# A change to a kernel

A Trainium2 kernel in raw Bass. Each change is traced through the code before it is run; then its result is given, and at the end why.

## The inputs

The reference program's inputs, by name, type and shape:

~~~text
x: float32 [6250, 128]
src: int32 [100000]
dst: int32 [100000]
edge_type_4: int32 [100000]
edge_type_64: int32 [100000]
edge_weight1: float32 [100000, 1]
L0_gnn_W1: float32 [4, 256, 128]
L0_gnn_b1: float32 [4, 128]
L0_gnn_W2: float32 [4, 128, 128]
L0_gnn_b2: float32 [4, 128]
L0_gnn_attn_w: float32 [4, 256]
L0_gnn_attn_b: float32 [4]
L0_gnn_w_ih: float32 [384, 128]
L0_gnn_w_hh: float32 [384, 128]
L0_gnn_b_ih: float32 [384]
L0_gnn_b_hh: float32 [384]
L0_gnn_ln_gamma: float32 [128]
L0_gnn_ln_beta: float32 [128]
L1_gnn_high_atts: float32 [1, 128]
L1_gnn_diff_atts: float32 [1, 128]
L2_gnn_weight: float32 [8, 128, 128]
L2_gnn_w_comp: float32 [64, 8]
L2_gnn_h_bias: float32 [128]
L2_gnn_loop_weight: float32 [128, 128]
L3_gnn_W1: float32 [128, 128]
L3_gnn_b1: float32 [128]
L3_gnn_W2: float32 [128, 128]
L3_gnn_b2: float32 [128]
L3_gnn_W3: float32 [128, 128]
L3_gnn_b3: float32 [128]
~~~

## The kernel

This version passes the check below. Parts that the changes do not touch are left out, as marked.

~~~python
import numpy as np
import concourse.bass as bass
from concourse import mybir
from contextlib import ExitStack
F32 = mybir.dt.float32
BF16 = mybir.dt.bfloat16
I32 = mybir.dt.int32
ALU = mybir.AluOpType
ACT = mybir.ActivationFunctionType
AX = mybir.AxisListType.X
ds = bass.ds
P = 128
N, E, H = 6250, 100000, 128
TYPES, RELS, BASES = 4, 64, 8
EPS = 1e-5
ALPHA = 0.5
LOWEST = -1e30
NW = -(-N // P) + 1
NP = NW * P
LASTW, LASTN = N // P, N % P
EC = -(-E // P)
LAST_EC = E - (P - 1) * EC
# ... lines 23 to 28 stand in the diff
GROUPS = TILES // G
TP = TILES + STEP
SLOTS = P * TILES
DT = -(-EC // G) * G
DG = DT // G
SLOTS_D = P * DT
assert EC + NW - 1 <= TILES
BUCKETS = TYPES * NW
REAL = TYPES * (NW - 1)
CHUNK = REAL // 2
VG = -(-(EC + REAL - 1) // G)
VT = VG * G
COLS = 4
BATCH = 4
KG = -(-EC // COLS)
PF, SF = 6, 2
# ... lines 45 to 51 stand in the diff
BY_ROWS = 3
EARLIER = BY_ROWS * (-(-EC // (COLS * BATCH)))
EARLY = EARLIER + 24
BY_TAKEN, BY_STEP, BY_GRU = 3, 4, 12
MANY = 4 * P
CHUNKS = [(w, min(w + 8, NW)) for w in range(0, NW, 8)]
FOURS = [(w, min(w + 4, NW)) for w in range(0, NW, 4)]
QH, QB = KG // 2, 28
QR = 3 * QB
WCOLS = 16
WCHUNKS = -(-EC // WCOLS)
BLOCKS = KG // QB
assert QH * 2 == KG and BLOCKS * QB == KG and QR <= P and QH <= P
FIELD_CHUNKS = 7
FIELD_ROWS = DT // FIELD_CHUNKS
FIELDS = (F_KEY, F_SRCT, F_REL, F_WEIGHT)
HALF = TILES // 2
assert FIELD_ROWS * FIELD_CHUNKS == DT and FIELD_ROWS <= P
REG_DVE, REG_PE, REG_SP = 32, 64, 96
PLACES, NEEDED, FREED = DG + VG, DG + VG + TILES, DG + VG + TILES + GROUPS
def bcast_mid(ap, n):
    return ap.unsqueeze(1).to_broadcast([ap.shape[0], n, ap.shape[1]])
def bcast_last(ap, n):
    return ap.unsqueeze(2).to_broadcast([ap.shape[0], ap.shape[1], n])
class Scope:
    def __init__(self, nc, name):
        self.nc, self.name, self.ctx, self.work, self.sems = nc, name, ExitStack(), ExitStack(), []
    def __enter__(self):
        self.ctx.__enter__()
        return self
    def __exit__(self, *a):
        self.work.close()
        if self.sems and a[0] is None:
            with self.nc.Block() as block:
                @block.sync
                def _(sp):
                    for semaphore in self.sems:
                        sp.sem_clear(semaphore)
        return self.ctx.__exit__(*a)
    def sb(self, name, shape, dt=F32):
        return self.ctx.enter_context(self.nc.sbuf_tensor(f"{self.name}_{name}", shape, dt))
    def ps(self, name, shape, dt=F32):
        return self.ctx.enter_context(self.nc.psum_tensor(f"{self.name}_{name}", shape, dt))
    def sem(self, name):
        self.sems.append(self.ctx.enter_context(self.nc.semaphore(f"{self.name}_{name}")))
        return self.sems[-1]
    def block(self):
        return self.work.enter_context(self.nc.Block())
def chained(engine, semaphore):
    count = [0]
    def link(instruction):
        count[0] += 1
        instruction.then_inc(semaphore, 1)
        engine.wait_ge(semaphore, count[0])
    return link
def wait(engine, semaphore, value):
    if not isinstance(value, int) or value > 0:
        engine.wait_ge(semaphore, value)
def for_windows(engine, body):
    for z in range(2):
        body(z, z, True)
    with engine.Fori(1, NW // 2) as i:
        for z in range(2):
            body(2 * i + z, z, False)
def for_groups(engine, stages, ring=R, groups=GROUPS):
    lags = [lag for lag, _ in stages]
    iters = groups // ring
    def step(k, i, r):
        for lag, stage in stages:
            g = k - lag
            if not isinstance(g, int) or 0 <= g < groups:
                stage(g, (r - lag) % ring, i + (r - lag) // ring)
    for k in range(min(0, *lags, 0), ring):
        step(k, k // ring, k % ring)
    with engine.Fori(1, iters - 1) as i:
        for r in range(ring):
            step(ring * i + r, i, r)
    for k in range(ring * (iters - 1), groups + max(lags)):
        step(k, k // ring, k % ring)
def each_group(stages, groups, ring):
    lags = [lag for lag, _ in stages]
    for k in range(min(lags), groups + max(lags)):
        for lag, stage in stages:
            if 0 <= k - lag < groups:
                stage(k - lag, (k - lag) % ring)
def gather_groups(pool, ring, freed, gathered, parts, groups=GROUPS):
    for g in range(groups):
        slot = g % ring
        wait(pool, freed, g - ring + 1)
        for j in range(G):
            for rows, table, slots, field in parts:
                index = slots[:, G * g + j, field:field + 1].bitcast(I32)
                pool.indirect_dma_start(out=rows[:, slot, j, :], out_offset=None, in_=table[:, :],
                                        in_offset=bass.IndirectOffsetOnAxis(ap=index, axis=0)).then_inc(gathered[slot], 16)
def scatter_by_source(pool, K, D, first, last):
    for c in range(first, last):
        pool.indirect_dma_start(out=D["slots_s"][:, :], out_offset=bass.IndirectOffsetOnAxis(ap=K["row_s"][:, c:c + 1], axis=0),
                                in_=K["pays"][:, c, :], in_offset=None).then_inc(K["scattered"][2 + c % 2], 16)
def flat(ap):
    return ap.rearrange("p a f -> p (a f)")
def bring_windows(pool, q, parts):
    def bring(w, z, first):
        wait(pool, q["turned"], w - 1)
        pool.sem_inc(q["turns"], 1)
        for whole, staged in parts:
            last = pool.tensor_copy(staged[:, z, :], flat(whole[:, ds(w, 1), :]))
        last.then_inc(q["brought"], 1)
    for_windows(pool, bring)
def for_steps(engine, stages):
    for_groups(engine, stages, 2, NW)
def norm_vector(v, link, q, X, Y, tmp, st, n, relu=True):
    link(v.tensor_reduce(st[:, 0, :], X[:, :, :], AX, ALU.add))
    link(v.tensor_scalar(st[:, 0, :], st[:, 0, :], 1.0 / H, None, ALU.mult))
    v.tensor_tensor(Y[:, :, :], X[:, :, :], bcast_last(st[:, 0, :], H), ALU.subtract).then_inc(q["centred"], 1)
    v.wait_ge(q["squared"], 2 * n + 1)
    link(v.tensor_reduce(st[:, 1, :], tmp[:, :, :], AX, ALU.add))
    v.tensor_scalar(st[:, 1, :], st[:, 1, :], 1.0 / H, EPS, ALU.mult, ALU.add).then_inc(q["centred"], 1)
    v.wait_ge(q["squared"], 2 * n + 2)
    link(v.reciprocal(st[:, 1, :], st[:, 2, :]))
    link(v.tensor_tensor(Y[:, :, :], Y[:, :, :], bcast_last(st[:, 1, :], H), ALU.mult))
    if relu:
        link(v.tensor_scalar(Y[:, :, :], Y[:, :, :], 0.0, None, ALU.max))
def norm_scalar(act, q, Y, tmp, st, n):
    act.wait_ge(q["centred"], 2 * n + 1)
    act.activation(tmp[:, :, :], Y[:, :, :], ACT.Square).then_inc(q["squared"], 1)
    act.wait_ge(q["centred"], 2 * n + 2)
    act.activation(st[:, 2, :], st[:, 1, :], ACT.Sqrt).then_inc(q["squared"], 1)
def load_nodes(sp, X, x, loaded):
    sp.dma_start(X[:, 0:LASTW, :], x[0:LASTW * P, :].rearrange("(w p) h -> p w h", p=P)).then_inc(loaded, 16)
    sp.dma_start(X[0:LASTN, LASTW, :], x[LASTW * P:N, :]).then_inc(loaded, 16)
class Ranking:
    def __init__(self, s, K, name, n, ring, bucket, slot, psum, count_bank, total, base_banks, together, place, numbers=None, by_window=False):
        self.K, self.n, self.ring, self.bucket, self.slot, self.psum = K, n, ring, bucket, slot, psum
        self.count_bank, self.total, self.base_banks, self.together = count_bank, total, base_banks, together
        self.per = 512 // n if n > 128 else COLS
        self.numbers, self.counting, self.counting_hots = numbers, 1 if by_window else KG, 0 if by_window else KG
        self.counts = place(2 * n)[0:QH, :].rearrange("p (h n) -> p h n", h=2)
        self.whole = place(n)[0:QR, :].bitcast(I32)
        self.pieces = place(BLOCKS * n // 2)[0:QR, :].bitcast(BF16).rearrange("p (b n) -> p b n", b=BLOCKS)
        self.own = place(2 * COLS * n).rearrange("p (z c) -> p z c", z=2) if together else None
        self.hot, self.used, self.counted, self.totalled, self.firsts, self.based, self.pieced, self.ranked, self.owned, self.picked = (
# ... lines 193 to 195 left out
    def hot_of(self, i, j, count=1):
        return self.ring[:, i % 4, j * self.n:(j + count) * self.n]
# ... lines 198 to 238 left out
    def slots(self, pe, k):
# ... lines 240 to 257 left out
    def pick(self, v, k, rows):
# ... lines 259 to 273 left out
        if k % BATCH == BATCH - 1 or k == KG - 1:
            v.wait_ge(self.picked, k + 1)
            rows(COLS * (k // BATCH) * BATCH, min(COLS * (k + 1), EC))
def prologue(nc, A, D, K, region):
    with Scope(nc, "pro") as s:
# ... lines 279 to 319 left out
        payd = K["slots"][:, 0:EC, :]
# ... lines 321 to 369 left out
        def _(sp):
# ... lines 371 to 399 left out
            sp.dma_start(K["slots"][:, :, :], D["slots_d"][0:SLOTS_D, :].rearrange("(p t) f -> p t f", t=DT)).then_inc(q["slots_in"], 16)
# ... lines 401 to 472 left out
        def _(v):
# ... lines 474 to 535 left out
            def rows_of(slot, row, done, tiles):
                def rows(c0, c1):
# ... lines 538 to 548 left out
                return rows
            rows = rows_of(slot_d, row_d, q["rows_d"], DT)
            D_.hots(v, KG + 1)
            for k in range(KG):
# ... lines 553 to 556 left out
                D_.pick(v, k, rows)
# ... lines 558 to 586 left out
            v.tensor_scalar(by_pe[:, :, 0:G], fours(inti, REG_PE), R0 * G - 1, None, ALU.bitwise_and)
# ... lines 588 to 605 left out
            v.tensor_scalar(regs[REG_SP:REG_SP + 1, PLACES:PLACES + TILES], inti[REG_SP:REG_SP + 1, 0:TILES], R3 * G - 1, None, ALU.bitwise_and)
            link(v.tensor_scalar(group[REG_SP:REG_SP + 1, 0:GROUPS],
                                 inti[REG_SP:REG_SP + 1, 0:TILES].rearrange("a (g j) -> a g j", j=G)[:, :, G - 1], 2, None, ALU.logical_shift_right))
            link(v.tensor_scalar(regs[REG_SP:REG_SP + 1, NEEDED:NEEDED + GROUPS], group[REG_SP:REG_SP + 1, 0:GROUPS], 1.0, None, ALU.add))
# ... lines 610 to 629 left out
            rows = rows_of(slot_s, row_s, q["rows_s"], TILES)
            for w in range(NW):
# ... lines 632 to 649 left out
                for k in ranked_with(w):
                    if k + 2 < KG:
                        S_.hots(v, KG + k + 2)
                    S_.pick(v, k, rows)
# ... lines 654 to 666 left out
        def _(pe):
# ... lines 668 to 686 left out
            for k in range(KG):
                if k % QB == QB // 4 and k // QB + 1 < BLOCKS:
                    D_.base(pe, k // QB + 1, first)
                D_.slots(pe, k)
# ... lines 691 to 724 left out
            for w in range(NW):
# ... lines 726 to 736 left out
                for k in ranked_with(w):
                    S_.slots(pe, k)
# ... lines 739 to 745 left out
            m.then_inc(q["table"], 1)
def load_windows_of(nc, K, side, g, before=0):
    if isinstance(g, int):
        first = max(G * g - before, 0)
        at = slice(first, G * (g + 1))
    else:
        at = ds(g * G - before, G + before)
    _, windows = nc.values_load_multi_w_load_instructions(
        K["tile_win"][0:1, side, at], engines=[mybir.EngineType.DVE], min_val=0, max_val=NW - 1,
        skip_runtime_bounds_check_because="the chip clamps the windows to NW - 1 as it works them out")
    return [windows[0]] * (G + before - len(windows)) + list(windows)
def edges0(nc, A, D, K, region):
    with Scope(nc, "edge0") as s:
        place = K["x"][:, :, :].rearrange("p w h -> p (w h)")
        used = [0]
        def view(n):
            used[0] += n
            return place[:, used[0] - n:used[0]]
        rows = view(R0 * G * SW).rearrange("p (r c) -> p r c", c=SW)
        hotT = view(2 * G * P).rearrange("p (z n) -> p z n", z=2)
        hidden = view(2 * G * SW).rearrange("p (z g c) -> p z g c", z=2, g=G)
        assert used[0] <= NW * H
        hot = s.sb("hot", [P, 4, G, P])
        p_t = s.ps("p_t", [P, 2, 512])
        p_h = s.ps("p_h", [P, 2, 2, 512])
        p_a = s.ps("p_a", [P, 2, 512])
        q = {n: s.sem(n) for n in ("counted", "hot", "turned", "copied", "summed", "scored", "hidden", "product", "added",
                                   "tiles_in", "freed")}
        gathered = [K["pool_sems"].pop() for _ in range(R0)]
        block = s.block()
        slots, regs = K["slots"], K["regs"]
        sums, table = region[:, 0:BUCKETS, :], region[:, 1:BUCKETS + 1, :]
        two = G // 2
        def load_registers(engine, row, first, count, most):
            _, values = nc.values_load_multi_w_load_instructions(
                regs[row:row + 1, first:first + count], engines=[engine], min_val=0, max_val=most,
                skip_runtime_bounds_check_because="the chip bounds the tiles and buckets as it works them out")
            return list(values)
        @block.sync
        def _(sp):
            def tile_in(g, slot, turn):
                sp.wait_ge(gathered[slot], 16 * G * (turn + 1))
                sp.sem_inc(q["tiles_in"], 1)
            def tile_out(g, slot, turn):
                at = slice(g, g + 1) if isinstance(g, int) else ds(g, 1)
                pairs = sp.value_load(regs[REG_SP:REG_SP + 1, at], min_val=1, max_val=VG)
                sp.wait_ge(q["summed"], pairs)
                sp.sem_inc(q["freed"], 1)
            for_groups(sp, [(0, tile_in), (LAG0, tile_out)], R0, DG)
# ... lines 795 to 801 stand in the diff
            scatter_by_source(pool, K, D, EARLIER, EARLY)
        @block.vector
        def _(v):
            v.memset(hidden[:, :, :, H + 1:H + 2], 1.0).then_inc(q["counted"], 1)
            tile_and_bucket = {}
            def hots(g, slot):
                words = tile_and_bucket[g] = load_registers(mybir.EngineType.DVE, REG_DVE, G * g, G, DT * 256 - 1)
                wait(v, q["product"], g - 3)
                for j in range(G):
                    tile = (words[j] >> 8).with_bounds(min_val=0, max_val=DT - 1)
                    o = v.tensor_scalar(hot[:, slot, j, :], K["iota"][:, 0:P], slots[:, ds(tile, 1), F_KEYB],
                                        K["negoff"][:, G * g + j:G * g + j + 1], ALU.subtract, ALU.is_equal)
                o.then_inc(q["hot"], 1)
            def accumulate(g, slot):
                words = tile_and_bucket.pop(g)
                v.wait_ge(q["product"], g + 1)
                for j in range(G):
                    at = flat(sums[:, ds((words[j] & 255).with_bounds(min_val=0, max_val=BUCKETS - 1), 1), :])
                    wait(v, q["added"], G * g + j)
                    v.scalar_tensor_tensor(at, at, K["keep"][:, G * g + j:G * g + j + 1], p_a[:, j // two, (j % two) * SW:(j % two + 1) * SW],
                                           ALU.mult, ALU.add).then_inc(q["added"], 1)
            each_group([(3, accumulate), (-1, hots)], VG, 4)
        @block.tensor
        def _(pe):
            places_and_buckets = {}
            def registers(g, slot):
                places_and_buckets[g] = load_registers(mybir.EngineType.PE, REG_PE, 2 * G * g, 2 * G, BUCKETS - 1)
            def turn_hots(g, slot):
                pe.wait_ge(q["hot"], g + 1)
                wait(pe, q["copied"], g - 1)
                for j in range(G):
                    m = pe.transpose(p_t[:, slot % 2, j * P:(j + 1) * P], hot[:, slot, j, :], K["ident"][:, :])
                m.then_inc(q["turned"], 1)
            def inputs(g, slot):
                values = places_and_buckets.pop(g)
                pe.wait_ge(q["copied"], g + 1)
                wait(pe, q["hidden"], g - 1)
                for j in range(G):
                    place, bucket = values[j].with_bounds(min_val=0, max_val=R0 * G - 1), values[G + j]
                    at = p_h[:, slot % 2, j // two, (j % two) * SW:(j % two) * SW + H + 1]
                    pe.matmul(at, K["ident"][:, :], flat(rows[:, ds(place, 1), 0:H + 1]), start=True, stop=False)
                    m = pe.matmul(at, hotT[:, slot % 2, j * P:(j + 1) * P], flat(table[:, ds(bucket, 1), 0:H + 1]), start=False, stop=True)
                m.then_inc(q["summed"], 1)
            def outputs(g, slot):
                pe.wait_ge(q["hidden"], g + 1)
                wait(pe, q["added"], G * g)
                for j in range(G):
                    m = pe.matmul(p_a[:, j // two, (j % two) * SW:(j % two + 1) * SW], hot[:, slot, j, :], hidden[:, slot % 2, j, :], start=True, stop=True)
                m.then_inc(q["product"], 1)
# ... lines 851 to 853 left out
        def _(act):
            def copy_hots(g, slot):
                groups = act.value_load(regs[REG_SP:REG_SP + 1, DG + g:DG + g + 1], min_val=1, max_val=DG)
                act.wait_ge(q["turned"], g + 1)
                wait(act, q["summed"], g - 1)
                act.wait_ge(q["tiles_in"], groups)
                act.activation(hotT[:, slot % 2, :], p_t[:, slot % 2, :], ACT.Copy).then_inc(q["copied"], 1)
            def hide(g, slot):
                z = slot % 2
                act.wait_ge(q["summed"], g + 1)
                wait(act, q["product"], g - 1)
# ... lines 865 to 873 left out
def middle(nc, A, D, K, region):
# ... lines 875 to 877 left out
    with Scope(nc, "mid") as s:
# ... lines 879 to 885 left out
        def view(n, z=1, parts=P):
            used[0] += n
            assert used[0] <= NW * H
            at = place[0:parts, used[0] - n:used[0]]
            return at.rearrange("p (z c) -> p z c", z=z) if z > 1 else at
        w2 = view(TYPES * H, TYPES)
        b2 = view(H, parts=TYPES)
# ... lines 893 to 896 left out
        cT, aT = view(MANY, parts=TYPES), view(MANY)
# ... lines 898 to 913 left out
        rows = flat_region[:, NW * H:NW * (H + HW)].rearrange("p (w c) -> p w c", w=NW)
# ... lines 915 to 930 left out
        slots = K["slots"]
# ... lines 932 to 938 left out
        def _(sp):
# ... lines 940 to 954 left out
            sp.dma_start(D["pair_src"].bitcast(I32), src_of[:, :]).then_inc(q["pairs_out"], 16)
# ... lines 956 to 968 left out
            sp.dma_start(D["tab1"].rearrange("(w p) c -> p w c", p=P), rows).then_inc(q["stored"], 16)
# ... lines 970 to 983 left out
        def _(pe):
            pe.wait_ge(q["source_floats"], 1)
            for c in range(FIELD_CHUNKS):
                wait(pe, q["field_out"], c - 1)
                for n, field in enumerate(FIELDS):
                    m = pe.transpose(p_t[0:FIELD_ROWS, c % 2, n * P:(n + 1) * P], slots[:, c * FIELD_ROWS:(c + 1) * FIELD_ROWS, field], K["ident"][:, :])
# ... lines 990 to 1066 left out
        def _(act):
            act.activation(slots[:, :, F_SRCT], slots[:, :, F_SRC].bitcast(I32), ACT.Copy).then_inc(q["source_floats"], 1)
# ... lines 1069 to 1128 left out
            act.activation(rows[:, :, 0:H], hid[:, :, :], ACT.Tanh).then_inc(q["rows_tanh"], 1)
# ... lines 1130 to 1132 left out
        def _(v):
# ... lines 1134 to 1237 left out
            v.memset(rows[:, :, H + 2:HW], 0.0)
            link(v.memset(rows[:, :, H:H + 1], 1.0))
            norm_vector(v, link, q, hid, hid, tmp, st, 0, relu=False)
            v.wait_ge(q["x_loaded"], 16 * 6)
            link(v.tensor_copy(factors[:, 0:2, :], gb[:, :, :]))
            link(v.tensor_tensor(hid[:, :, :], hid[:, :, :], bcast_mid(factors[:, 0, :], NW), ALU.mult))
            link(v.tensor_tensor(hid[:, :, :], hid[:, :, :], bcast_mid(factors[:, 1, :], NW), ALU.add))
            for w0, w1 in FOURS:
                o = v.tensor_tensor(X[:, w0:w1, :], X[:, w0:w1, :], hid[:, w0:w1, :], ALU.add)
            link(o)
            norm_vector(v, link, q, X, hid, tmp, st, 1)
            v.nop().then_inc(q["ready"], 1)
            link(v.scalar_tensor_tensor(factors[:, 2, :], hd[:, 1, :], -ALPHA, hd[:, 0, :], ALU.mult, ALU.add))
            v.wait_ge(q["rows_tanh"], 1)
            link(v.tensor_tensor(tmp[:, :, :], rows[:, :, 0:H], bcast_mid(factors[:, 2, :], NW), ALU.mult))
            v.tensor_reduce(rows[:, :, H + 1], tmp[:, :, :], AX, ALU.add).then_inc(q["rows_done"], 1)
            v.tensor_scalar(K["dis"][:, :], K["dis"][:, :], 1.0, None, ALU.add).then_inc(q["degree"], 1)
            v.wait_ge(q["root"], 1)
            v.reciprocal(K["dis"][:, :], K["dis"][:, :]).then_inc(q["dve"], 1)
def edges1(nc, D, K, acc):
    with Scope(nc, "edge1") as s:
        slots = s.sb("slots", [P, TP, SF])
        rows = s.sb("rows", [P, R1, G, HW])
        other = s.sb("other", [P, 2, G, P])
        score = s.sb("score", [P, 2, G, P])
        dev = s.sb("dev", [P, 2, G, P])
        prob = s.sb("prob", [P, 2, G, P])
        scaled = s.sb("scaled", [P, 2, G, H + 1])
        tmax = s.sb("tmax", [P, 2, G])
        newmax = s.sb("newmax", [P, 1 + R1 * G])
        lastmax = s.sb("lastmax", [P, 2, G])
        row = s.sb("row", [1, 2, TP])
        reset = s.sb("reset", [P, 2, TP // 2])
        ratio = s.sb("ratio", [P, 4, 2, G])
        p_v = s.ps("p_v", [P, 2, 512])
        p_t = s.ps("p_t", [P, 2, 512])
        p_u = s.ps("p_u", [P, 2, 2, 512])
        q = {n: s.sem(n) for n in ("loaded", "cleared", "other_done", "score_done", "score_turned",
                                   "tmax_done", "dev_done", "exp_done", "turned", "prob_done", "sums", "newmax_done",
                                   "carried", "lastmax_done", "ratio_in", "ratio_done", "scaled_done", "added",
                                   "changes", "reset_sum", "pairs_in")}
        gathered = [K["pool_sems"].pop() for _ in range(R1)]
        block = s.block()
        @block.sync
        def _(sp):
            sp.dma_start(slots[:, 0:TILES, :], D["slots_s"][0:SLOTS, :].rearrange("(p t) f -> p t f", t=TILES)).then_inc(q["loaded"], 16)
            sp.dma_start(K["pair_key"][:, :], D["pair_key"]).then_inc(q["pairs_in"], 16)
            sp.dma_start(K["pair_src"][:, :, 0], D["pair_src"]).then_inc(q["pairs_in"], 16)
            sp.wait_ge(q["pairs_in"], 32)
        @block.gpsimd
        def _(pool):
            pool.wait_ge(q["loaded"], 16)
            gather_groups(pool, R1, q["sums"], gathered, [(rows, D["tab1"], slots, 0)])
        @block.scalar
        def _(act):
            act.wait_ge(q["loaded"], 16)
            act.wait_ge(q["cleared"], 1)
            def scores(g, slot, turn):
                act.wait_ge(q["other_done"], g + 1)
                act.wait_ge(gathered[slot], 16 * G * (turn + 1))
                wait(act, q["score_turned"], g - 1)
                for j in range(G):
                    a = act.activation(score[:, slot % 2, j, :], other[:, slot % 2, j, :], ACT.Identity, scale=LOWEST,
                                       bias=rows[:, slot, j, H + 1:H + 2])
                a.then_inc(q["score_done"], 1)
            def exps(g, slot, turn):
                act.wait_ge(q["dev_done"], g + 1)
                act.activation(dev[:, slot % 2, :, :], dev[:, slot % 2, :, :], ACT.Exp, scale=-1.0).then_inc(q["exp_done"], 1)
            def scale_sums(g, slot, turn):
                z = slot % 2
                act.wait_ge(q["ratio_in"], g + 1)
                act.activation(ratio[:, slot % 4, :, :], ratio[:, slot % 4, :, :], ACT.Exp, scale=-1.0).then_inc(q["ratio_done"], 1)
                act.wait_ge(q["ratio_done"], g + 1)
                act.wait_ge(q["sums"], g + 1)
                wait(act, q["added"], G * (g - 1))
                for j in range(G):
                    a = act.activation(scaled[:, z, j, :], p_u[:, z, j // 2, (j % 2) * HW:(j % 2) * HW + H + 1], ACT.Copy,
                                       scale=ratio[:, slot % 4, 1, j:j + 1])
                a.then_inc(q["scaled_done"], 1)
            def weights(g, slot, turn):
                act.wait_ge(q["turned"], g + 1)
                wait(act, q["sums"], g - 1)
                act.activation(prob[:, slot % 2, :, :], p_t[:, slot % 2, :].rearrange("p (g n) -> p g n", g=G), ACT.Copy).then_inc(q["prob_done"], 1)
            for_groups(act, [(0, scores), (1, exps), (3, scale_sums), (2, weights)], R1)
        @block.vector
        def _(v):
            v.memset(slots[:, TILES:TP, :], 0.0)
            v.memset(acc[:, :, :], 0.0)
            v.memset(newmax[:, 0:1], LOWEST)
            v.memset(row[:, 1, 0:1], 0.0)
            v.tensor_copy(row[:, 0, :], K["tile_win"][0:1, 1, :]).then_inc(q["cleared"], 1)
            v.wait_ge(q["cleared"], 1)
            v.tensor_tensor(row[:, 1, 1:TP], row[:, 0, 1:TP], row[:, 0, 0:TP - 1], ALU.not_equal).then_inc(q["changes"], 1)
            v.wait_ge(q["reset_sum"], 1)
            v.tensor_scalar(reset[:, :, :], p_v[:, :, 0:TP // 2], 2 * LOWEST, None, ALU.mult).then_inc(q["changes"], 1)
            v.wait_ge(q["changes"], 2)
            v.wait_ge(q["loaded"], 16)
            resets = reset[:, :, :].rearrange("p a t -> p (a t)")
            def others(g, slot, turn):
                wait(v, q["score_done"], g - 1)
                v.tensor_tensor(other[:, slot % 2, :, :], bcast_mid(K["iota"][:, 0:P], G),
                                bcast_last(slots[:, ds(g * G, G), 1], P), ALU.not_equal).then_inc(q["other_done"], 1)
            def maxima(g, slot, turn):
                z = slot % 2
                v.wait_ge(q["score_turned"], g + 1)
# ... lines 1343 to 1350 left out
            def running_maxima(g, slot, turn):
# ... lines 1352 to 1355 left out
                if slot == 0 and (not isinstance(g, int) or g):
                    v.tensor_copy(newmax[:, 0:1], newmax[:, R1 * G:R1 * G + 1]).then_inc(q["carried"], 1)
# ... lines 1358 to 1375 left out
            for_groups(v, [(4, sum_of(0)), (1, maxima), (4, sum_of(1)), (-1, others), (4, sum_of(2)), (1, deviations), (4, sum_of(3)),
                           (2, running_maxima)], R1)
        @block.tensor
        def _(pe):
# ... lines 1380 to 1396 left out
            def products(g, slot, turn):
# ... lines 1398 to 1400 left out
                for j in range(G):
                    m = pe.matmul(p_u[:, z, j // 2, (j % 2) * HW:(j % 2) * HW + H + 1], prob[:, z, j, :], rows[:, slot, j, 0:H + 1], start=True, stop=True)
                m.then_inc(q["sums"], 1)
            for_groups(pe, [(1, turn_scores), (3, products), (2, turn_weights)], R1)
# ... lines 1405 to 1431 left out
def finish1_tables2(nc, A, D, K, attended, acc):
    X, hid = K["x"], K["h"]
    C = BASES * H
    with Scope(nc, "tab2") as s:
# ... lines 1436 to 1446 left out
        q = {n: s.sem(n) for n in ("dve", "ready", "tanh_done", "centred", "squared", "varied", "rooted", "normed",
                                   "loaded", "turned", "copied", "product", "out_a", "out_b")}
        stored = [s.sem(f"stored{z}") for z in range(2)]
        block = s.block()
        tab = D["tab2"].rearrange("(w p) c -> w p c", p=P)
# ... lines 1452 to 1464 left out
        def _(pe):
# ... lines 1466 to 1470 left out
            def products(w):
# ... lines 1472 to 1477 left out
                pe.matmul(p_l[:, z, 0:H], hT[:, z, :], wl[:, :], start=True, stop=True).then_inc(q["product"], 1)
# ... lines 1479 to 1484 left out
        def _(act):
            square, root = roots_by_chunks(act, q, hid, tmp, st)
            def turned(w):
                act.wait_ge(q["turned"], w + 1)
                wait(act, q["product"], w - 1)
                act.activation(hT[:, w % 2, :], p_t[:, w % 2, 0:P], ACT.Copy).then_inc(q["copied"], 1)
            def out(w):
                act.wait_ge(q["product"], w + 1)
# ... lines 1493 to 1505 left out
                            turned(0)
                        if w + 1 < NW:
                            turned(w + 1)
                        out(w)
        @block.vector
        def _(v):
            link = chained(v, q["dve"])
            centre, variance, divide = norm_by_chunks(v, link, q, X, hid, tmp, st)
            def out(w):
                z = w % 2
                v.wait_ge(q["product"], w + 1)
                wait(v, stored[z], (w - z) * 8)
                v.tensor_copy(o[:, z, C // 2:C], p_z[:, z, 1, :]).then_inc(q["out_b"], 1)
                v.tensor_tensor(acc[:, w, :], p_l[:, z, 0:H], bias[:, :], ALU.add).then_inc(q["out_b"], 1)
            link(v.tensor_scalar(inv[:, :], attended[:, :, H], 1e-30, None, ALU.max))
            link(v.reciprocal(inv[:, :], inv[:, :]))
            for w0, w1 in CHUNKS:
                v.tensor_tensor(hid[:, w0:w1, :], attended[:, w0:w1, 0:H], bcast_last(inv[:, w0:w1], H), ALU.mult).then_inc(q["ready"], 1)
            for i in range(LAST + 3):
                if i < LAST:
                    w0, w1 = CHUNKS[i]
                    v.wait_ge(q["tanh_done"], i + 1)
                    link(v.tensor_tensor(X[:, w0:w1, :], X[:, w0:w1, :], tmp[:, w0:w1, :], ALU.add))
                    centre(i)
                if 0 <= i - 1 < LAST:
                    variance(i - 1)
                if 0 <= i - 2 < LAST:
                    divide(i - 2)
                if i == 3:
                    v.wait_ge(q["loaded"], 48)
                if i - 3 >= 0:
                    for w in range(*CHUNKS[i - 3]):
                        out(w)
def edges2(nc, D, K, acc):
    C = BASES * H
    VB = BASES // 2
    LINKS = 1 + G * (VB - 2)
    PARTS = [0, 1, *range(VB, BASES)]
    with Scope(nc, "edge2") as s:
        rows = s.sb("rows", [P, R, G, C])
        onehot = s.sb("onehot", [P, 2, G, P])
        coef = s.sb("coef", [P, TILES, BASES])
        p_m = s.ps("p_m", [P, 2, 512])
        q = {n: s.sem(n) for n in ("loaded", "onehot_done", "chain", "scaled", "product", "added")}
        gathered = [K["pool_sems"].pop() for _ in range(R)]
        block = s.block()
        slots = K["slots"]
        @block.sync
        def _(sp):
            sp.dma_start(coef[:, :, :], D["coef"].rearrange("p (t b) -> p t b", b=BASES)).then_inc(q["loaded"], 16)
        @block.gpsimd
        def _(pool):
            gather_groups(pool, R, q["product"], gathered, [(rows, D["tab2"], K["pair_src"], 0)])
        @block.scalar
        def _(act):
            act.wait_ge(q["loaded"], 16)
            def scale(g, slot, turn):
                act.wait_ge(gathered[slot], 16 * G * (turn + 1))
                for j in range(G):
                    for b in range(VB, BASES):
                        part = rows[:, slot, j, b * H:(b + 1) * H]
                        a = act.activation(part, part, ACT.Copy, scale=coef[:, ds(G * g + j, 1), b])
                a.then_inc(q["scaled"], 1)
            for_groups(act, [(0, scale)])
        @block.vector
        def _(v):
            v.wait_ge(q["loaded"], 16)
            def hots(g, slot):
                wait(v, q["product"], g - 1)
                v.tensor_tensor(onehot[:, slot % 2, :, :], bcast_mid(K["iota"][:, 0:P], G),
                                bcast_last(K["pair_key"][:, ds(g * G, G)], P), ALU.is_equal).then_inc(q["onehot_done"], 1)
            def chain(g, slot, turn):
                sums = not isinstance(g, int) or g >= 2
                w = load_windows_of(nc, K, 0, g - 2) if sums else None
                v.wait_ge(gathered[slot], 16 * G * (turn + 1))
                if sums:
                    v.wait_ge(q["product"], g - 1)
                both = rows[:, slot, :, 0:2 * H].rearrange("p g (b h) -> p g b h", b=2)
                v.tensor_tensor(both, both, coef[:, ds(G * g, G), 0:2].unsqueeze(3).to_broadcast([P, G, 2, H]), ALU.mult).then_inc(q["chain"], 1)
                done = 0
                for b in range(2, VB):
                    for j in range(G):
                        if sums and (j == 0 or (b, j) == (VB - 1, G // 2)):
                            accumulate(g - 2, (slot - 2) % R, done, w)
                            done += 1
                        if (b, j) == (2, 0):
                            hots(g, slot)
                        first = rows[:, slot, j, 0:H]
                        v.wait_ge(q["chain"], LINKS * g + (1 if b == 2 else 2 + (b - 3) * G + j))
                        v.scalar_tensor_tensor(first, rows[:, slot, j, b * H:(b + 1) * H], coef[:, ds(G * g + j, 1), b], first,
                                               ALU.mult, ALU.add).then_inc(q["chain"], 1)
                if sums:
                    for j in range(done, G):
                        accumulate(g - 2, (slot - 2) % R, j, w)
            def accumulate(g, slot, j, w):
                at = flat(acc[:, ds(w[j], 1), :])
                wait(v, q["added"], G * g + j)
                v.tensor_tensor(at, at, p_m[:, slot % 2, j * P:(j + 1) * P], ALU.add).then_inc(q["added"], 1)
            def last_sums(g, slot, turn):
                if isinstance(g, int) and g >= GROUPS - 2:
                    v.wait_ge(q["product"], g + 1)
                    w = load_windows_of(nc, K, 0, g)
                    for j in range(G):
                        accumulate(g, slot, j, w)
            for_groups(v, [(0, chain), (2, last_sums)])
        @block.tensor
        def _(pe):
            def products(g, slot, turn):
# ... lines 1614 to 1618 left out
                for j in range(G):
                    at = p_m[:, z, j * P:(j + 1) * P]
                    for n, b in enumerate(PARTS):
                        m = pe.matmul(at, onehot[:, z, j, :], rows[:, slot, j, b * H:(b + 1) * H], start=(n == 0), stop=(n == len(PARTS) - 1))
                m.then_inc(q["product"], 1)
            for_groups(pe, [(0, products)])
def table_rows(v, q, K, acc, p_y, n):
    w0, w1 = FOURS[n]
    v.wait_ge(q["product"], n + 1)
    v.tensor_tensor(acc[:, w0:w1, :], p_y[:, n % 2, 0:P * (w1 - w0)].rearrange("p (w h) -> p w h", h=H),
                    bcast_last(K["dis"][:, w0:w1], H), ALU.mult).then_inc(q["out"], 1)
def table_products(pe, q, source, hT, wt, p_t, p_y, ident, ready):
# ... lines 1631 to 1638 left out
    for n, (w0, w1) in enumerate(FOURS):
# ... lines 1640 to 1645 left out
        m.then_inc(q["product"], 1)
# ... lines 1647 to 1651 left out
def finish2_table3(nc, A, D, K, acc):
    X, hid = K["x"], K["h"]
    with Scope(nc, "fin2") as s:
# ... lines 1655 to 1660 left out
        q = {n: s.sem(n) for n in ("dve", "centred", "squared", "varied", "rooted", "normed", "loaded", "turned", "copied", "product", "out", "stored")}
# ... lines 1662 to 1672 left out
        def _(act):
            square, root = roots_by_chunks(act, q, hid, tmp, st)
            def turned(n):
                act.wait_ge(q["turned"], n + 1)
                wait(act, q["product"], n - 1)
# ... lines 1678 to 1703 left out
def finish3_table3(nc, A, D, K, layer, acc):
    with Scope(nc, f"tab3_{layer}") as s:
# ... lines 1706 to 1711 left out
        q = {n: s.sem(n) for n in ("loaded", "scaled", "turned", "copied", "product", "out", "stored")}
# ... lines 1713 to 1720 left out
            pe.wait_ge(q["loaded"], 32)
            table_products(pe, q, lambda n, w: scaled[:, n % 2, (w - FOURS[n][0]) * H:(w - FOURS[n][0] + 1) * H], hT, wt, p_t, p_y, K["ident"],
                           lambda n: pe.wait_ge(q["scaled"], n + 1))
        @block.scalar
        def _(act):
            act.wait_ge(q["loaded"], 32)
            for n, (w0, w1) in enumerate(FOURS):
                act.wait_ge(q["turned"], n + 1)
                wait(act, q["product"], n - 1)
                act.activation(hT[:, n % 2, 0:P * (w1 - w0)], p_t[:, n % 2, 0:P * (w1 - w0)], ACT.Relu, bias=bias[:, 0:1]).then_inc(q["copied"], 1)
        @block.vector
        def _(v):
            def scale(n):
                w0, w1 = FOURS[n]
                wait(v, q["turned"], n - 1)
                v.tensor_tensor(scaled[:, n % 2, 0:H * (w1 - w0)].rearrange("p (w h) -> p w h", h=H), acc[:, w0:w1, :],
                                bcast_last(K["dis"][:, w0:w1], H), ALU.mult).then_inc(q["scaled"], 1)
            for n in range(len(FOURS) + 2):
                if n < len(FOURS):
                    scale(n)
                if n - 2 >= 0:
                    v.wait_ge(q["scaled"], n - 1)
                    table_rows(v, q, K, acc, p_y, n - 2)
def edges3(nc, A, D, K, layer, acc):
    with Scope(nc, f"edge3_{layer}") as s:
        rows = s.sb("rows", [P, R3 * G, H])
        onehot = s.sb("onehot", [P, 2, G, P])
        psum = s.ps("psum", [P, 2, 512])
        numbers = s.ps("numbers", [P, 512])
        bias = s.sb("bias", [P, H]) if layer == 1 else None
        q = {n: s.sem(n) for n in ("bias_in", "numbered", "rows_added", "onehot_done", "product", "added", "tiles_in", "freed", "ready")}
        gathered = [K["pool_sems"].pop() for _ in range(R3)]
        block = s.block()
        slots = K["slots"]
        regs = K["regs"]
        @block.sync
        def _(sp):
            def tile_in(g, slot, turn):
                sp.wait_ge(gathered[slot], 16 * G * (turn + 1))
                sp.sem_inc(q["tiles_in"], 1)
            def tile_out(g, slot, turn):
                at = slice(FREED + g, FREED + g + 1) if isinstance(g, int) else ds(FREED + g, 1)
                pairs = sp.value_load(regs[REG_SP:REG_SP + 1, at], min_val=1, max_val=GROUPS)
                sp.wait_ge(q["product"], pairs)
                sp.sem_inc(q["freed"], 1)
            if layer == 1:
                sp.dma_start(bias[:, :], A["L3_gnn_b3"].rearrange("(a h) -> a h", a=1).to_broadcast([P, H])).then_inc(q["bias_in"], 16)
                sp.wait_ge(q["bias_in"], 16)
            for_groups(sp, [(0, tile_in), (LAG0, tile_out)], R3, DG)
# ... lines 1770 to 1776 stand in the diff
        @block.scalar
        def _(act):
            for g in range(GROUPS):
                groups = act.value_load(regs[REG_SP:REG_SP + 1, NEEDED + g:NEEDED + g + 1], min_val=1, max_val=DG)
                act.wait_ge(q["tiles_in"], groups)
                act.sem_inc(q["ready"], 1)
        @block.vector
        def _(v):
            v.tensor_copy(numbers[:, 0:P], K["iota"][:, 0:P]).then_inc(q["numbered"], 1)
            if layer == 1:
                v.wait_ge(q["bias_in"], 16)
                v.tensor_copy(numbers[:, P:P + H], bias[:, :]).then_inc(q["numbered"], 1)
                for w0, w1 in FOURS:
                    o = v.tensor_tensor(K["x"][:, w0:w1, :], K["x"][:, w0:w1, :], K["h"][:, w0:w1, :], ALU.add)
                o.then_inc(q["rows_added"], 1)
                v.wait_ge(q["rows_added"], 1)
                v.wait_ge(q["numbered"], 2)
                v.tensor_tensor(K["x"][:, :, :], K["x"][:, :, :], bcast_mid(numbers[:, P:P + H], NW), ALU.add).then_inc(q["rows_added"], 1)
            v.wait_ge(q["numbered"], 2 if layer == 1 else 1)
            def hots(g, slot, turn):
                wait(v, q["product"], g - 1)
                v.tensor_tensor(onehot[:, slot % 2, :, :], bcast_last(K["pair_key"][:, ds(g * G, G)], P),
                                bcast_mid(numbers[:, 0:P], G), ALU.is_equal).then_inc(q["onehot_done"], 1)
            def accumulate(g, slot, turn):
                w = load_windows_of(nc, K, 0, g)
                v.wait_ge(q["product"], g + 1)
                for j in range(G):
                    at = flat(acc[:, ds(w[j], 1), :])
                    wait(v, q["added"], G * g + j)
                    v.tensor_tensor(at, at, psum[:, slot % 2, j * P:(j + 1) * P], ALU.add).then_inc(q["added"], 1)
            for_groups(v, [(-1, hots), (0, accumulate)], R3)
        @block.tensor
        def _(pe):
            places = {}
            def registers(g, slot):
                _, values = nc.values_load_multi_w_load_instructions(
                    regs[REG_SP:REG_SP + 1, PLACES + G * g:PLACES + G * (g + 1)], engines=[mybir.EngineType.PE], min_val=0, max_val=R3 * G - 1,
                    skip_runtime_bounds_check_because="the chip masks the places as it works them out")
                places[g] = list(values)
            def products(g, slot):
                values = places.pop(g)
                pe.wait_ge(q["onehot_done"], g + 1)
                pe.wait_ge(q["ready"], g + 1)
                wait(pe, q["added"], G * (g - 1))
                for j in range(G):
                    m = pe.matmul(psum[:, slot % 2, j * P:(j + 1) * P], onehot[:, slot % 2, j, :], flat(rows[:, ds(values[j], 1), :]), start=True, stop=True)
                m.then_inc(q["product"], 1)
            each_group([(0, registers), (1, products)], GROUPS, R3)
def finish_last(nc, out, K, acc):
# ... lines 1826 to 1844 left out
def build(nc, A, out, stop=99):
    def scratch(name, shape):
        return nc.dram_tensor(name, shape, F32).ap()
    D = {
        "slots_d": scratch("slots_d", [SLOTS_D + TILES - DT + SPARE, PF]), "slots_s": scratch("slots_s", [SLOTS + SPARE, SF]),
        "tile_of": scratch("tile_of", [1, TILES]), "pair_key": scratch("pair_key", [P, TILES]), "pair_src": scratch("pair_src", [P, TILES]),
        "tab_src": scratch("tab_src", [NP * TYPES, SW]),
        "rel_rows": nc.dram_tensor("rel_rows", [TILES, P], BF16).ap(),
        "coef": scratch("coef", [P, TILES * BASES]), "tab1": scratch("tab1", [NP, HW]), "tab2": scratch("tab2", [NP, BASES * H]),
# ... lines 1854 to 1856 left out
    with Scope(nc, "all") as s:
        K = {
# ... lines 1859 to 1863 left out
            "pool_sems": [s.ctx.enter_context(nc.semaphore(f"pool_dma{n}")) for n in range(R0 + R + 3 * R3 + R1)],
# ... lines 1865 to 1868 left out
        K["slots"] = s.sb("slots", [P, DT, PF])
# ... lines 1870 to 1877 left out
        with Scope(nc, "acc2") as a:
            acc = a.sb("acc", [P, NW, H])
            K["pair_key"], K["pair_src"] = a.sb("pair_key", [P, TILES]), a.sb("pair_src", [P, TILES, 1])
# ... lines 1881 to 1908 left out
~~~

## The check

Each version is built for the chip and then run in the instruction-level simulator with its race detector on. The run must end, and the outputs must be finite and agree with the reference within bounds. A version can fail by a data race, a semaphore race, a deadlock, NaN or inf, wrong values, a read of memory that it has not written, or a refusal by the build. The simulator fills memory that was never written with NaN and refuses most reads of bytes that still belong to an earlier tile.

## Change 1, to the kernel above

~~~diff
--- before.py
+++ after.py
@@ -23,6 +23,7 @@
 SPARE = EC - LAST_EC
 G, R, R1 = 4, 4, 8
 R3 = 8
+LEAD = 4
 R0 = 8
 STEP = 32
 TILES = -(-(-(-E // P) + NW) // STEP) * STEP
@@ -45,7 +46,7 @@
 F_SRC, F_SRCT, F_KEYB, F_KEY, F_REL, F_WEIGHT = range(6)
 SW = H + 2
 HW = H + 4
-LAG0 = 3
+LAG0 = 1
 BATCH_TILES = 16
 STEPS = TILES // BATCH_TILES
 assert STEPS * BATCH_TILES == TILES and 2 * RELS == P
@@ -795,7 +796,7 @@
         @block.gpsimd
         def _(pool):
             for g in range(DG):
-                wait(pool, q["freed"], g - R0 + 1)
+                wait(pool, q["freed"], g - LEAD + 1)
                 for j in range(G):
                     pool.indirect_dma_start(out=rows[:, (g % R0) * G + j, :], out_offset=None, in_=D["tab_src"][:, :],
                                             in_offset=bass.IndirectOffsetOnAxis(ap=slots[:, G * g + j, F_SRCT:F_SRCT + 1].bitcast(I32), axis=0)).then_inc(gathered[g % R0], 16)
@@ -1770,7 +1771,7 @@
         @block.gpsimd
         def _(pool):
             for g in range(DG):
-                wait(pool, q["freed"], g - R3 + 1)
+                wait(pool, q["freed"], g - LEAD + 1)
                 for j in range(G):
                     pool.indirect_dma_start(out=rows[:, (g % R3) * G + j, :], out_offset=None, in_=D[f"tab3_{layer}"][:, :],
                                             in_offset=bass.IndirectOffsetOnAxis(ap=slots[:, G * g + j, F_SRC:F_SRC + 1].bitcast(I32), axis=0)).then_inc(gathered[g % R3], 16)
~~~

### Trace

1. Hunks in order.
   - A new constant `LEAD = 4` is added beside `R3 = 8` and `R0 = 8`.
   - `LAG0` goes from 3 to 1. It sets how far `tile_out` trails `tile_in` on SP, in `edges0` and `edges3`.
   - The Pool gather loop in `edges0` waits on `freed` for `g - LEAD + 1` instead of `g - R0 + 1`. The slot `g % R0`, `rows` and `gathered` are untouched.
   - The `edges3` gather loop gets the same wait. No shape, bank or byte count changes.

2. Constants: EC = 782, DT = 784, DG = 196, NW = 50, TILES = 832, GROUPS = 208, VG = ceil(977/4) = 245. `for_groups(sp, ..., R0, DG)` has iters = 24, so the plain head is k = 0..7, `Fori(1, 23)` covers k = 8..183, and the tail is `range(184, 196 + 1)`.
   - At k = 0 only `tile_in(0)` runs.
   - At k = 1, `tile_in(1)` and then `tile_out(0)` run.
   - At i = 1, r = 0, the stage is g = 7, slot 7, turn 0.
   - At k = 196 only `tile_out(195)` runs.
   - Every group is freed once, in order. The trip counts close.

3. Do the Pool and SP waits form a cycle? Gathers 0..3 have wait values of at most 0, so `wait` emits nothing. Gather 4 waits for `freed` >= 1, which `tile_out(0)` gives at k = 1 after `tile_in(1)`. In the middle, `tile_in(100)` needs gather 100, hence `freed` >= 97. After step 99, `freed` is 99, so the wait is met with room. Gather 195 needs 192, and steps up to 194 give 194. This cycle closes with two groups to spare.

4. Does `tile_out(g)` wait on work that needs a tile group not yet admitted? It runs at step g+1, when `tiles_in` is g+2. In `edges3` it executes `sp.wait_ge(q["product"], pairs)`.
   - Suppose pairs are ordered by tile and every tile has at least one. A group of four holding a pair of tile 4g+3 or earlier then reaches at most tile 4g+6, in tile group g+1.
   - `NEEDED` is the last tile shifted right by 2, plus 1, hence at most g+2. `act.wait_ge(q["tiles_in"], groups)` is met.
   - If the count rounds up by one when it falls on a boundary, that group holds tiles 4g+4..4g+7, again g+2.
   - The lines that fill the freed counts are left out; both natural roundings fit with no spare group.

5. Does `edges3` need later pair groups before `product` p+1? `products(p)` waits for `onehot_done` p+1, `ready` p+1 and `added` 4(p-1). DVE runs `hots(k+1)`, which waits for `product` >= k, and then `accumulate(k)`. None needs pair group p+1 to be ready. ACT raises `ready` in order. No cycle.

6. `edges0` waits for `summed` >= pairs. `inputs(p)` needs `copied` p+1 and `hidden` p-1.
   - `copy_hots(p)` needs `turned` p+1, `summed` p-1 and the tile count, at most g+2 by step 4.
   - A cycle would need `copy_hots(p+1)` first, since that could call for g+3. `turn_hots(p+2)` asks only `copied` >= p+1, and `hide(p-2)` asks `summed` p-1.
   - So only PE running `turn_hots` three groups ahead of `inputs`, or ACT running `copy_hots` three ahead of `hide`, would close it. Both stage lists are left out; double buffers make smaller leads natural.
   - DVE's `hots(p+2)` asks `product` >= p-1, which groups before p satisfy.

7. Can a slot be overwritten early? Gather g+8 now waits for `freed` >= g+5, where it formerly waited for g+1. `tile_out(g)` precedes this, and it waited for the last PE read of group g. The new wait is strictly later, so `rows` has no new overlap.

8. Can `gathered[slot]` be met by other increments? The Trainium skill warns that DMAs in flight sharing a semaphore can fill a wait early. Here `tile_in` waits for all 64 of the turn, 16 from each of four gathers. The next turn's gathers need `freed` g+5, after that wait on SP. Only SP increments `tiles_in` and `freed`. This closes.

9. `scatter_by_source` still follows the 196 gathers and only starts later. Nothing printed orders an earlier access against it by the old lead.

10. Weighing: the gather window is tighter, so only a deadlock is in play. The riskiest wait is `tile_out(g)` with `tiles_in` at g+2, closed by four pairs reaching at most one tile group on. The residual doubt is the unseen counts and stage lags. The forecast is a pass.

Verdict before the run: it passes the check (chance of passing: 84 in 100).

### Result

The version passed the check.

## Why change 1 passed

A near version deadlocked:

~~~text
DeadlockException: Deadlock detected!
simulate(): machine quiescent with 6 timeline(s) still parked — deadlock:
  Core 0: SP waits for PL, PL waits for SP.
  The program has branches, so an instruction said to be still to come may never run.
  Core 0: SP is stuck at I-15711 (EventSemaphore, just before kernel.py:792): pool_dma40 (Sem140) is 0 and must be >= 64. PL I-16170 (DMACopy, kernel.py:801) would add 16, but comes 1 instruction after I-16169, where PL is stuck; 99 more instructions would add to it.
[cut]
~~~

From that version to this one:

~~~diff
--- before.py
+++ after.py
@@ -24,5 +24,5 @@
 G, R, R1 = 4, 4, 8
 R3 = 8
-LEAD = 3
+LEAD = 4
 R0 = 8
 STEP = 32
@@ -47,5 +47,5 @@
 SW = H + 2
 HW = H + 4
-LAG0 = 3
+LAG0 = 1
 BATCH_TILES = 16
 STEPS = TILES // BATCH_TILES
@@ -136,8 +136,8 @@
             if 0 <= k - lag < groups:
                 stage(k - lag, (k - lag) % ring)
-def gather_groups(pool, ring, lead, freed, gathered, parts, groups=GROUPS):
+def gather_groups(pool, ring, freed, gathered, parts, groups=GROUPS):
     for g in range(groups):
         slot = g % ring
-        wait(pool, freed, g - lead + 1)
+        wait(pool, freed, g - ring + 1)
         for j in range(G):
             for rows, table, slots, field in parts:
@@ -1289,5 +1289,5 @@
         def _(pool):
             pool.wait_ge(q["loaded"], 16)
-            gather_groups(pool, R1, 5, q["sums"], gathered, [(rows, D["tab1"], slots, 0)])
+            gather_groups(pool, R1, q["sums"], gathered, [(rows, D["tab1"], slots, 0)])
         @block.scalar
         def _(act):
@@ -1557,5 +1557,5 @@
         @block.gpsimd
         def _(pool):
-            gather_groups(pool, R, 3, q["product"], gathered, [(rows, D["tab2"], K["pair_src"], 0)])
+            gather_groups(pool, R, q["product"], gathered, [(rows, D["tab2"], K["pair_src"], 0)])
         @block.scalar
         def _(act):
~~~

The easiest place to break is the ring of Pool and SP. At step k, SP runs `tile_in(k)` before `tile_out(k - LAG0)`, so `freed` is then k - LAG0. Gather k sits behind `wait(pool, q["freed"], g - LEAD + 1)`. The code therefore needs LAG0 <= LEAD - 1. Here 1 <= 3: gather k asks k - 3 and k - 1 is there, two groups to spare.

The near version had 3 and 3. Gather 3 asked `freed` >= 1, yet `tile_out(0)` comes at step 3, behind `tile_in(3)`, which asks 64 from gather 3. The message shows this: SP parked with `pool_dma40` at 0 of 64, PL parked one instruction before the DMA that would add 16. That DMA and 99 more make 100, which fits slot 3 (25 groups of four); the pairing with group 3 is likely, as the message does not name it.

A shorter `LAG0` also makes `tile_out(g)` wait for pairs with only g + 2 tile groups admitted. The printed `NEEDED` lines take a pair group's last tile, shift by 2 and add 1. With tiles in order and none empty, a pair group holding a tile of group g reaches g + 1 at most, so it asks at most g + 2. The freed counts are left out; the passing run supports them.

On a chip. No chip run of this version is shown, and a pass in the simulator leaves that open.

The trace in hindsight. No step's conclusion proves false here, but the "only" in step 6 is too strong: `outputs(g)` waits for `hidden` g+1, so if PE ran `outputs(p-1)` before `inputs(p)`, ACT running `copy_hots` two ahead of `hide` could close the cycle too. Step 3 decided it: after step 99 `freed` is 99 against the 97 that gather 100 asks, recounted as correct, with the same two to spare at gather 195. Steps 4 and 6 carried the second risk. Step 4 assumed ordered, non-empty tiles and freed counts that are left out; step 6 guessed from "double buffers make smaller leads natural" about stage lists that are not printed. Step 7's claim that `tile_out(g)` waits for the last PE read also rests on those counts. The passing run settles these for the simulated input only; it does not show the margin in steps 4 and 6.

To carry over. When a gather's lead or a freeing stage's lag changes, compare them: where the admit stage runs before the free stage in each step, the lag must be at most lead - 1. Then check that the work the free stage waits for needs no group admitted later.
